# A change to a kernel

A Trainium2 kernel in Tile for eight cores. Each change is traced through the code before it is run; then its result is given, and at the end why.

## The inputs

From the reference program:

~~~python
kernel_name = 'mk_flamingo_gated_d2_seqx_r8_d9e3c0'
~~~

The reference program's inputs, by name, type and shape, before any split over the cores:

~~~text
x: bfloat16 [4, 256, 128]
ctx_1024: bfloat16 [4, 256, 128]
g_xattn: bfloat16 [2]
g_ffn: bfloat16 [2]
L0_xattn_W_q: bfloat16 [128, 128]
L0_xattn_W_k: bfloat16 [128, 128]
L0_xattn_W_v: bfloat16 [128, 128]
L0_xattn_b_v: bfloat16 [128]
L0_xattn_W_o: bfloat16 [128, 128]
L0_xattn_b_o: bfloat16 [128]
L0_ffn_A: bfloat16 [6, 100, 16]
L0_ffn_B: bfloat16 [6, 16, 128]
L0_ffn_w_gate: bfloat16 [128, 6]
L0_ffn_wt_w: bfloat16 [128, 128]
L0_ffn_wt_b: bfloat16 [128]
L0_ffn_wd_w: bfloat16 [128, 128]
L0_ffn_wd_b: bfloat16 [128]
L0_ffn_scale: bfloat16 [1]
L1_xattn_Wq: bfloat16 [128, 512]
L1_xattn_Wk: bfloat16 [128, 512]
L1_xattn_Wv: bfloat16 [128, 512]
L1_xattn_Wo: bfloat16 [512, 128]
L1_xattn_bo: bfloat16 [128]
L1_ffn_W1: bfloat16 [8, 128, 512]
L1_ffn_b1: bfloat16 [8, 512]
L1_ffn_W2: bfloat16 [8, 512, 128]
L1_ffn_b2: bfloat16 [8, 128]
L1_ffn_Wr: bfloat16 [128, 8]
L1_ffn_br: bfloat16 [8]
L1_ffn_gamma: bfloat16 [128]
L1_ffn_beta: bfloat16 [128]
~~~

## The kernel

This version passes the check below.

~~~python
import numpy as np
import ml_dtypes
import concourse.tile as tile
import concourse.bass as bass
from concourse import mybir
from concourse.libnrt import (
    PhysicalAddress,
    get_dma_mask_from_physical,
    logical_to_physical_core_id,
)
F32 = mybir.dt.float32
BF16 = mybir.dt.bfloat16
U32 = mybir.dt.uint32
I32 = mybir.dt.int32
U8 = mybir.dt.uint8
ACT = mybir.ActivationFunctionType
ALU = mybir.AluOpType
AX = mybir.AxisListType
ET = mybir.EngineType
NEG = -1.0e30
LOGEPS = float(np.log(np.finfo(np.float32).eps))
EXPZERO = -87.33654
SUM_LO, SUM_HI = 1.0e-30, 1.0e30
WARM0 = 5
NOK = 128 * (25 + 25 + 1)
def input_shard_spec():
    return {
        "x": (("core_a", "core_b"), None, None),
        "ctx_1024": (("core_a", "core_b"), None, None),
    }
def _consts():
    bf = ml_dtypes.bfloat16
    m = np.full((128, 2, 256), NEG, np.float32)
    key = np.arange(128)[:, None]
    for h in range(2):
        row = 2 * np.arange(128)[None, :] + h
        for kb in range(2):
            kk = key + 128 * kb
            keep = (kk < row) | ((row == 0) & (kk == 0))
            m[:, h, kb * 128:(kb + 1) * 128][keep] = 0.0
    f = np.zeros((128, 24), np.float32)
    for p in range(128):
        f[p, (p % 32) // 8] = 1.0
    f[:, 4] = 1.0
    f[1:, 14] = 1.0
    f[:, 5] = 1e-5
    f[:, 6] = -30.0
    f[:, 8:14] = np.arange(6)[None, :]
    for p in range(96):
        f[p, 16 + p // 16] = 1.0
    return m.astype(bf), f
def kernel(tc, ins, outs):
    nc = tc.nc
    out = outs[0]
    msk_np, f_np = _consts()
    msk_d = nc.inline_tensor(msk_np, name="msk_tab")
    f32c_d = nc.inline_tensor(f_np, name="f32c_tab")
    sp, act, pool = nc.sync, nc.scalar, nc.gpsimd
    ve, pe = nc.vector, nc.tensor
    with (
        tc.tile_pool(name="w", bufs=1) as W,
        tc.tile_pool(name="wk", bufs=2) as K,
        tc.tile_pool(name="psS", bufs=4, space=bass.MemoryType.PSUM) as PS,
        tc.tile_pool(name="psC", bufs=2, space=bass.MemoryType.PSUM) as PC,
        tc.tile_pool(name="psP", bufs=2, space=bass.MemoryType.PSUM) as PP,
        tc.manual_schedule(engines={ET.PE, ET.Activation, ET.DVE, ET.Pool}),
    ):
        def wt(shape, dt, name):
            return W.tile(shape, dt, name=name)
        def load(name, shape, ap, eng, dt=BF16):
            t = wt(shape, dt, "t_" + name)
            eng.dma_start(out=t[:], in_=ap)
            return t
        eps = wt([128, 1], F32, "eps")
        ve.memset(eps[:], 1e-5)
        eps_t = eps[:]
        warm = wt([128, 512], BF16, "warm")
        ve.memset(warm[:], 0.0)
        cst = wt([128, 256], BF16, "cst")
        ones = cst[:, 128:256]
        ident = cst[:, 0:128]
        pool.memset(ones, 1.0)
        pool.affine_select(ident, ones, pattern=[[1, 128]], compare_op=ALU.is_equal, fill=0.0, base=0, channel_multiplier=-1)
        negid = wt([128, 128], BF16, "negid")
        ve.tensor_scalar(negid[:], ident, NEG, None, ALU.mult)
        cen = wt([128, 128], BF16, "cen")
        ve.tensor_scalar(cen[:], ident, -1.0 / 128.0, None, ALU.add)
        xall = load("xall", [128, 2, 128], ins["x"][0].rearrange("(p s) d -> p s d", s=2), sp)
        act.preload_act_table_set("natural_log_exp_and_others")
        ctx = load("ctx", [128, 2, 128], ins["ctx_1024"][0].rearrange("(t p) d -> p t d", p=128), act)
        wk0 = load("wk0", [128, 128], ins["L0_xattn_W_k"][:, :], sp)
        mall = load("mall", [128, 2, 256], msk_d[:, :, :], sp)
        wq0 = load("wq0", [128, 128], ins["L0_xattn_W_q"][:, :], sp)
        fc = load("fc", [128, 24], f32c_d[:, :], sp, F32)
        warm_ps = PC.tile([128, 512], F32, name="warm_ps", tag="c")
        def warmup(n, cols=512):
            for _ in range(n):
                pe.matmul(warm_ps[:, 0:cols], warm[:, 0:128], warm[:, 0:cols], start=True, stop=True)
        def fill(t, n, cols=512):
            for _ in range(n):
                pe.matmul(t[:, 0:cols], warm[:, 0:128], warm[:, 0:cols], start=True, stop=True)
        pid_ve = nc.vector.partition_id()
        h_ve = nc.vector.snap(pid_ve % 2)
        pair_ve = nc.vector.snap(pid_ve // 2)
        warmup(WARM0)
        pid_pe = nc.tensor.partition_id()
        h_pe = nc.tensor.snap(pid_pe % 2)
        warmup(1, 128)
        wv0 = load("wv0", [128, 128], ins["L0_xattn_W_v"][:, :], sp)
        gx = load("gx", [128, 2], ins["g_xattn"][:].unsqueeze(0).to_broadcast([128, 2]), pool)
        gf = load("gf", [128, 2], ins["g_ffn"][:].unsqueeze(0).to_broadcast([128, 2]), pool)
        fA = load("fA", [100, 6, 16], ins["L0_ffn_A"].rearrange("e l r -> l e r"), sp)
        fB = load("fB", [96, 128], ins["L0_ffn_B"].rearrange("e r c -> (e r) c"), sp)
        wdw = load("wdw", [128, 128], ins["L0_ffn_wd_w"][:, :], sp)
        wtw = load("wtw", [128, 128], ins["L0_ffn_wt_w"][:, :], sp)
        wo0 = load("wo0", [128, 128], ins["L0_xattn_W_o"][:, :], sp)
        wg = load("wg", [128, 6], ins["L0_ffn_w_gate"][:, :], sp)
        wk1 = load("wk1", [128, 512], ins["L1_xattn_Wk"][:, :], sp)
        wq1 = load("wq1", [128, 512], ins["L1_xattn_Wq"][:, :], sp)
        wv1 = load("wv1", [128, 512], ins["L1_xattn_Wv"][:, :], sp)
        wo1 = wt([128, 2, 2, 128], BF16, "t_wo1")
        wo1_d = ins["L1_xattn_Wo"].rearrange("(a t b p) d -> t p a b d", a=2, t=2, b=2)
        for t in range(2):
            for a in range(2):
                sp.dma_start(out=wo1[64 * t:64 * t + 64, a], in_=wo1_d[t, :, a])
        w1 = load("w1", [128, 8, 512], ins["L1_ffn_W1"].rearrange("e d f -> d e f"), sp)
        w2 = load("w2", [128, 32, 128], ins["L1_ffn_W2"].rearrange("e (k p) d -> p (e k) d", p=128), sp)
        b1 = load("b1", [4, 8, 128], ins["L1_ffn_b1"].rearrange("e (k f) -> k e f", k=4), sp)
        bdm = fc[0:96, 16:22]
        fsc = load("fsc", [128, 1], ins["L0_ffn_scale"][:].unsqueeze(0).to_broadcast([128, 1]), pool)
        bv0 = load("bv0", [128, 1], ins["L0_xattn_b_v"][:].unsqueeze(1), pool)
        bo0 = load("bo0", [1, 128], ins["L0_xattn_b_o"][:].unsqueeze(0), pool)
        wtb = load("wtb", [128, 1], ins["L0_ffn_wt_b"][:].unsqueeze(1), pool)
        wdb = load("wdb", [1, 128], ins["L0_ffn_wd_b"][:].unsqueeze(0), pool)
        iot = wt([128, 6], U32, "iot")
        V9 = wt([128, 2, 16, 9], BF16, "V9")
        pool.memset(V9[:], 1.0)
        PBt = []
        for g in range(4):
            pb = wt([128, 4, 128], BF16, f"pB{g}")
            pool.memset(pb[:, :, 0:64], 0.0)
            PBt.append(pb)
        bo1 = load("bo1", [128, 128], ins["L1_xattn_bo"][:].unsqueeze(0).to_broadcast([128, 128]), pool)
        wr = load("wr", [128, 8], ins["L1_ffn_Wr"][:, :], pool)
        br = load("br", [1, 8], ins["L1_ffn_br"][:].unsqueeze(0), pool)
        b2 = load("b2", [1, 1024], ins["L1_ffn_b2"].rearrange("e f -> (e f)").unsqueeze(0), pool)
        gam = load("gam", [128, 128], ins["L1_ffn_gamma"][:].unsqueeze(0).to_broadcast([128, 128]), pool)
        bet = load("bet", [128, 128], ins["L1_ffn_beta"][:].unsqueeze(0).to_broadcast([128, 128]), pool)
        lgs = wt([128, 8], F32, "lgs")
        pool.memset(lgs[:], -3.0e38)
        VW = wt([100, 6, 129], BF16, "VW")
        pool.memset(VW[:], 1.0)
        tg = wt([128, 4], F32, "tg")
        fs2 = wt([128, 1], F32, "fs2")
        bo0s = wt([1, 128], BF16, "bo0s")
        wdbs = wt([1, 128], BF16, "wdbs")
        V3 = wt([128, 2, 8, 65], BF16, "V3")
        wo1s = wt([128, 4, 128], BF16, "wo1s")
        bo1s = wt([128, 128], F32, "bo1s")
        oh4 = wt([4, 4, 128], BF16, "oh4")
        every = wt([1, 8, 8], F32, "every")
        gat = wt([128, 4, 2, 128], BF16, "gat")
        wrf = wt([128, 8], F32, "wrf")
        gamf = wt([128, 128], F32, "gamf")
        betf = wt([128, 128], F32, "betf")
        brf = wt([1, 8], F32, "brf")
        onef = wt([1, 128], F32, "onef")
        def pool_after_tg():
            pool.tensor_copy(iot[:], fc[:, 8:14])
            ve.tensor_tensor(fs2[:], fsc[:], tg[:, 2:3], ALU.mult)
            ve.tensor_scalar(bo0s[:], bo0[:], tg[0:1, 0:1], None, ALU.mult)
            ve.tensor_scalar(wdbs[:], wdb[:], fs2[0:1, :], None, ALU.mult)
            pool.memset(V3[:, :, :, 64:65], 1.0)
            pool.memset(gat[:], 0.0)
            pool.tensor_scalar(wo1s[:], wo1[:].rearrange("p a b d -> p (a b) d"), tg[:, 1:2], None, ALU.mult)
        bo1r = wt([1, 128], BF16, "bo1r")
        def pool_mid():
            pool.tensor_scalar(bo1r[:], bo1[0:1, :], tg[0:1, 1:2], None, ALU.mult)
            pool.tensor_scalar(bo1s[:], bo1[:], tg[:, 1:2], None, ALU.mult)
            pool.memset(oh4[:], 1.0)
            pool.affine_select(oh4[:], oh4[:], pattern=[[1, 4], [0, 128]], compare_op=ALU.is_equal, fill=0.0, base=0, channel_multiplier=-1)
            pool.memset(onef[:], 1.0)
        def pool_late():
            pool.tensor_scalar(brf[:], br[:], 0.5, None, ALU.mult)
            pool.tensor_scalar(gamf[:], gam[:], tg[:, 3:4], None, ALU.mult)
            pool.tensor_scalar(betf[:], bet[:], tg[:, 3:4], None, ALU.mult)
        def cc_ps(name, shape=(128, 512), dt=F32):
            return PC.tile(list(shape), dt, name=name, tag="c")
        def pp_ps(name, shape=(128, 512), dt=F32):
            return PP.tile(list(shape), dt, name=name, tag="p")
        def s_ps(name, shape=(128, 512)):
            return PS.tile(list(shape), F32, name=name, tag="s")
        def ln_stats(src, name, hook=None):
            st = K.tile([128, 6], F32, name="st_" + name, tag="st")
            mv = W.tile([128, 2], F32, name="mv_" + name)
            rs = W.tile([128, 1], F32, name="rs_" + name)
            ve.bn_stats(st[:], src)
            ve.bn_aggr(mv[:], st[:])
            act.activation(rs[:], mv[:, 1:2], ACT.Ln, bias=eps_t, scale=1.0)
            act.activation(rs[:], rs[:], ACT.Exp, scale=-0.5)
            if hook:
                hook()
            return mv, rs
        def layernorm(src, name, hook=None):
            mv, rs = ln_stats(src, name, hook)
            xn = K.tile([128, 128], BF16, name="xn_" + name, tag="xn")
            ve.tensor_scalar(xn[:], src, mv[:, 0:1], rs[:], ALU.subtract, ALU.mult)
            return xn, mv, rs
        def to_T(src, name):
            pt = cc_ps("pT_" + name, (128, 128), BF16)
            pe.transpose(pt[:], src, ident)
            t = W.tile([128, 128], BF16, name="T_" + name)
            ve.tensor_copy(t[:], pt[:])
            return t
        def mm_rb(rsb, name):
            rb = cc_ps("rb_" + name)
            pe.matmul(rb[:, 0:128], rsb[:].to_broadcast([128, 128]), ident, start=True, stop=True)
            return rb[:, 0:128]
        sc1 = 1.0 / float(np.sqrt(8.0))
        sc2 = float(128.0 ** -0.5)
        sc3 = 0.125
        chk = wt([128, 25], F32, "chk")
        okc = wt([128, 3], BF16, "okc")
        ctxT_ps = cc_ps("ctxT_ps", (128, 2, 128), BF16)
        for t in range(2):
            pe.transpose(ctxT_ps[:, t, :], ctx[:, t, :], ident)
        xsl = xall[:, bass.ds(h_ve, 1), :].rearrange("p s d -> p (s d)")
        xn1, _, _ = layernorm(xsl, "s1")
        ctxT = wt([128, 256], BF16, "ctxT")
        act.copy(ctxT[:], ctxT_ps[:].rearrange("p t k -> p (t k)"))
        warmup(1, 384)
        xT = to_T(xn1[:], "s1")
        mh = mall[:, bass.ds(h_pe, 1), :]
        mk0 = mh[:, :, 0:64].to_broadcast([128, 4, 64])
        mk1 = mh[:, :, 192:256].to_broadcast([128, 4, 64])
        sA = [s_ps(f"sA{g}", (128, 4, 128)) for g in range(4)]
        def maskA(g):
            pe.matmul(sA[g][:, :, 0:64], ident, mk0, start=True, stop=False, skip_group_check=True)
        kT_ps = pp_ps("kT_ps")
        kT = wt([128, 256], BF16, "kT")
        q4 = wt([128, 4, 128], BF16, "q4")
        pe.matmul(kT_ps[:, 0:256], wk0[:], ctxT[:], start=True, stop=True)
        act.copy(kT[:], kT_ps[:, 0:256])
        maskA(0)
        q_ps = [cc_ps("q_ps0"), pp_ps("q_ps1")]
        for i in range(2):
            pe.matmul(q_ps[i][:, 0:128], wq0[:], xT[:], start=True, stop=True)
        for v in range(2):
            act.activation(q4[:, 2 * v, :], q_ps[0][:, 0:128], ACT.Copy, scale=fc[:, 2 * v:2 * v + 1])
            ve.tensor_scalar(q4[:, 2 * v + 1, :], q_ps[1][:, 0:128], fc[:, 2 * v + 1:2 * v + 2], None, ALU.mult)
        act.activation(tg[:, 0:2], gx[:], ACT.Exp, scale=2.0)
        act.activation(tg[:, 2:4], gf[:], ACT.Exp, scale=2.0)
        for g in range(1, 4):
            maskA(g)
        PA = [wt([128, 4, 128], BF16, f"pA{g}") for g in range(4)]
        for v in range(0, 4, 2):
            for g in range(4):
                r = slice(32 * g, 32 * g + 32)
                pe.matmul(sA[g][:, v:v + 2, :], kT[r, 0:128], q4[r, v:v + 2, :], start=False, stop=True, skip_group_check=True)
        for g in range(4):
            act.activation(PA[g][:], sA[g][:], ACT.Exp, scale=sc1)
        v_ps = pp_ps("v_ps")
        for kb in range(2):
            pe.matmul(v_ps[:, kb * 128:(kb + 1) * 128], ctxT[:, kb * 128:(kb + 1) * 128], wv0[:], start=True, stop=True)
        ve.tensor_copy(V9[:, :, :, 0:8], v_ps[:, 0:256].rearrange("p (k h d) -> p k h d", k=2, h=16))
        xo = wt([128, 128], BF16, "xo")
        ve.tensor_copy(xo[:], xsl)
        ve.tensor_scalar(tg[:], tg[:], 1.0, None, ALU.add)
        ve.reciprocal(tg[:], tg[:])
        ve.tensor_scalar(tg[:], tg[:], -2.0, 1.0, ALU.mult, ALU.add)
        pool_after_tg()
        wgc = wt([128, 6], F32, "wgc")
        aT_ps = pp_ps("aT_ps", (96, 100), BF16)
        pe.transpose(aT_ps[:], fA[:].rearrange("l e r -> l (e r)"), ident[0:100, 0:100])
        aTd = wt([96, 6, 100], BF16, "aTd")
        wdT_ps = cc_ps("wdT_ps", (128, 128), BF16)
        pe.transpose(wdT_ps[:], wdw[:], ident)
        po_ps1 = cc_ps("po")
        fill(po_ps1, 2)
        wdTs = wt([128, 128], BF16, "wdTs")
        wo0s = wt([128, 128], BF16, "wo0s")
        kT3 = wt([128, 4, 256], BF16, "kT3")
        wqT = wt([128, 4, 128], BF16, "wqT")
        G = wt([128, 8, 256], BF16, "G")
        TOK = wt([128, 6, 100], BF16, "TOK")
        ww = wt([128, 128], BF16, "ww")
        AC, VC = act.copy, ve.tensor_copy
        def mm_T(wsrc, c2, nm, alloc=pp_ps):
            k_ps = alloc(f"{nm}{c2}")
            for ci in range(2):
                c = 2 * c2 + ci
                pe.matmul(k_ps[:, ci * 256:(ci + 1) * 256], wsrc[:, c * 128:(c + 1) * 128], ctxT[:], start=True, stop=True)
            return k_ps
        def ev_T(dst, c2, k_ps, ev):
            ev(dst[:, 2 * c2:2 * c2 + 2, :], k_ps[:].rearrange("p (c k) -> p c k", c=2))
        def pc_T(dst, wsrc, c2, nm, ev):
            ev_T(dst, c2, mm_T(wsrc, c2, nm), ev)
        def mm_wqT():
            wqT_ps = pp_ps("wqT_ps", (128, 4, 128))
            for c in range(4):
                pe.matmul(wqT_ps[:, c, :], wq1[:, c * 128:(c + 1) * 128], cen[:], start=True, stop=True)
            return wqT_ps
        def ev_wqT(hf, wqT_ps):
            ve.tensor_copy(wqT[:, 2 * hf:2 * hf + 2], wqT_ps[:, 2 * hf:2 * hf + 2])
        def mm_TOK(hf):
            tk_ps = pp_ps(f"tk_ps{hf}")
            pe.matmul(tk_ps[:, 0:300], fB[:], aTd[:, hf * 3:hf * 3 + 3, :], start=True, stop=True)
            return tk_ps
        def ev_TOK(hf, tk_ps):
            act.copy(TOK[:, hf * 3:hf * 3 + 3, :], tk_ps[:, 0:300].rearrange("p (e l) -> p e l", e=3))
        def mm_VW(hf, vw_ps, es=range(3)):
            for e3 in es:
                e = hf * 3 + e3
                pe.matmul(vw_ps[:, e3, :], TOK[:, e, :], ww[:], start=(e3 == 0), stop=False, skip_group_check=True)
                pe.matmul(vw_ps[:, e3, :], wtb[:].to_broadcast([128, 100]), wdTs[:], start=False, stop=True, skip_group_check=True)
        def ev_VW(hf, vw_ps):
            act.activation(VW[:, hf * 3:hf * 3 + 3, 0:128], vw_ps[:], ACT.Copy, scale=fc[0:100, 14:15])
        def mm_G(i, alloc=pp_ps):
            g_ps = alloc(f"g_ps{i}")
            r = slice(64 * (i % 2), 64 * (i % 2) + 64)
            for ci in range(2):
                c = 2 * (i // 2) + ci
                pe.matmul(g_ps[:, ci * 256:(ci + 1) * 256], wqT[r, c, :], kT3[r, c, :], start=True, stop=True)
            return g_ps
        def ev_G(c, g_ps, ev):
            ev(G[:, 2 * c:2 * c + 2, :], g_ps[:].rearrange("p (t k) -> p t k", t=2))
        def mm_V(kb):
            v_ps = s_ps(f"v3_ps{kb}")
            pe.matmul(v_ps[:], ctxT[:, kb * 128:(kb + 1) * 128], wv1[:], start=True, stop=True)
            return v_ps
        def ev_V(kb, v_ps, ev):
            ev(V3[:, kb, :, 0:64], v_ps[:].rearrange("p (h d) -> p h d", h=8))
        po1 = po_ps1[:, 0:144].rearrange("p (h d) -> p h d", h=16)
        def pv(P, kb, gs):
            for g in gs:
                for v in range(4):
                    h = 4 * g + v
                    pe.matmul(po1[:, h, :], P[g][:, v, :], V9[:, kb, h, :], start=(kb == 0 and h == 0), stop=(kb == 1), skip_group_check=True)
        for g in range(4):
            t = s_ps(f"sB{g}", (128, 4, 64))
            r = slice(32 * g, 32 * g + 32)
            pe.matmul(t[:], ident, mk1, start=True, stop=False, skip_group_check=True)
            pe.matmul(t[:], kT[r, 128:256], q4[r, :, 64:128], start=False, stop=True, skip_group_check=True)
            act.activation(PBt[g][:, :, 64:128], t[:], ACT.Exp, scale=sc1)
            if g == 1:
                pv(PA, 0, (0, 1))
            if g == 2:
                ve.tensor_scalar(wdTs[:], wdT_ps[:], fs2[:], None, ALU.mult)
                ve.tensor_scalar(wo0s[:], wo0[:], tg[:, 0:1], None, ALU.mult)
                ve.tensor_tensor(aTd[:], aT_ps[:].unsqueeze(1).to_broadcast([96, 6, 100]), bdm.unsqueeze(2).to_broadcast([96, 6, 100]), ALU.mult)
        pv(PA, 0, (2,))
        ww_ps = s_ps("ww_ps")
        pe.matmul(ww_ps[:, 0:128], wtw[:], wdTs[:], start=True, stop=True)
        pe.matmul(ww_ps[:, 128:134], cen[:], wg[:], start=True, stop=True, skip_group_check=True)
        ve.tensor_copy(wgc[:], ww_ps[:, 128:134])
        pv(PA, 0, (3,))
        pv(PBt, 1, range(4))
        act.copy(ww[:], ww_ps[:, 0:128])
        for hf in range(2):
            ev_TOK(hf, mm_TOK(hf))
        k30 = mm_T(wk1, 0, "k3_ps", cc_ps)
        ev_T(kT3, 0, k30, AC)
        vws = [s_ps(f"vw_ps{hf}", (128, 3, 128))[0:100] for hf in range(2)]
        def s1_tail(po, z):
            fast = not z
            rec = K.tile([128, 16], F32, name="rec1" + z)[:] if z else chk[:, 0:16]
            ve.reciprocal(rec, po[:, :, 8])
            at = K.tile([128, 16, 8], BF16, name="at1" + z)
            ve.tensor_tensor(at[:], po[:, :, 0:8], rec.unsqueeze(2).to_broadcast([128, 16, 8]), ALU.mult)
            w_ps = s_ps("w_ps" + z)
            x1T_ps = s_ps("x1T_ps" + z)
            pt = cc_ps("pT_at1" + z, (128, 128), BF16)
            pe.matmul(w_ps[:, 0:128], ident, xo[:], start=True, stop=False)
            pe.matmul(w_ps[:, 0:128], ones[0:1, :], bo0s[:], start=False, stop=False)
            pe.transpose(pt[:], at[:].rearrange("p h d -> p (h d)"), ident)
            pe.matmul(x1T_ps[:, 0:128], xo[:], ident, start=True, stop=False)
            pe.matmul(x1T_ps[:, 0:128], bo0s[:], ones[0:1, :], start=False, stop=False)
            if fast:
                vws.append(mm_wqT())
            atT = W.tile([128, 128], BF16, name="T_at1" + z)
            ve.tensor_scalar(atT[:], pt[:], bv0[:], None, ALU.add)
            pe.matmul(w_ps[:, 0:128], atT[:], wo0s[:], start=False, stop=True)
            pe.matmul(x1T_ps[:, 0:128], wo0s[:], atT[:], start=False, stop=True)
            x1T = W.tile([128, 128], F32, name="x1T" + z)
            act.copy(x1T[:], x1T_ps[:, 0:128])
            if fast:
                mm_VW(0, vws[0])
            return w_ps[:, 0:128], x1T_ps, x1T
        x1s = s1_tail(po1, "")
        groups = [list(range(8))]
        with tc.collective(replica_groups=groups, shared_outs=[every[:], gat[:]], sems=2) as cc:
            acc0 = wt([128, 128], F32, "acc0")
            wr_ps = []
            def stage2(x1s, z):
                fast = not z
                x1p, x1T_ps, x1T = x1s
                rt = K.tile([128, 3], F32, name="rt" + z)
                def rt_ops(mv2, rs2):
                    pool.tensor_tensor(rt[:, 0:1], rs2[:], tg[:, 2:3], ALU.mult)
                    pool.tensor_scalar(rt[:, 1:2], mv2[:, 0:1], rt[:, 0:1], -1.0, ALU.mult, ALU.mult)
                    pool.tensor_scalar(rt[:, 2:3], rt[:, 0:1], 1.0, None, ALU.add)
                def argmax(lg_ps):
                    ve.tensor_copy(lgs[:, 0:6], lg_ps[:, 0:6])
                    mx8 = K.tile([128, 8], F32, name="mx8" + z)
                    ix8 = K.tile([128, 8], U32, name="ix8" + z)
                    ve.max(mx8[:], lgs[:])
                    ve.max_index(ix8[:], mx8[:], lgs[:])
                    return ix8
                def mask(ix8):
                    mkE = K.tile([128, 6], BF16, name="mkE" + z)
                    ve.tensor_tensor(mkE[:], iot[:], ix8[:, 0:1].to_broadcast([128, 6]), ALU.not_equal)
                    return mkE
                def mm_d(d_ps, es):
                    for e in es:
                        pe.matmul(d_ps[:, 0:129], PT2[:, e, :], VW[:, e, :], start=(e == 0), stop=(e == 5))
                def gate(z):
                    lg_ps = cc_ps("lg_ps" + z)
                    pe.matmul(lg_ps[:, 0:6], x1T[:], wgc[:], start=True, stop=True)
                    return lg_ps
                PT2 = K.tile([100, 6, 128], BF16, name="PT2" + z)
                s2h = []
                if fast:
                    st = K.tile([128, 6], F32, name="st_s2", tag="st")
                    mv2 = wt([128, 2], F32, "mv_s2")
                    nmu = wt([128, 1], BF16, "nmu")
                    rs2 = wt([128, 1], F32, "rs_s2")
                    rsb = wt([128, 1], BF16, "rsb_s2")
                    ve.bn_stats(st[:], x1p)
                    ve.bn_aggr(mv2[:], st[:])
                    act.activation(rs2[:], mv2[:, 1:2], ACT.Ln, bias=eps_t, scale=1.0)
                    act.activation(rsb[:], rs2[:], ACT.Exp, scale=-0.5)
                    ve.tensor_scalar(nmu[:], mv2[:, 0:1], -1.0, None, ALU.mult)
                    ev_wqT(0, vws[2])
                    lg_ps = gate("")
                    mm_VW(1, vws[1], (0,))
                    pe.matmul(x1T_ps[:, 0:128], nmu[:].to_broadcast([128, 128]), ident, start=False, stop=True, skip_group_check=True)
                    mm_VW(1, vws[1], (1, 2))
                    x1c = wt([128, 128], BF16, "x1c")
                    act.copy(x1c[:], x1T_ps[:, 0:128])
                    act.activation(rs2[:], rs2[:], ACT.Exp, scale=-0.5)
                    rt_ops(mv2, rs2)
                    pool_mid()
                    rb = mm_rb(rsb, "s2")
                    x2f = s_ps("s2_0")
                    ev_VW(0, vws[0])
                    ev_VW(1, vws[1])
                    g0 = mm_G(0)
                    ix8 = argmax(lg_ps)
                    x2T = W.tile([128, 128], BF16, name="T_s2")
                    ve.tensor_tensor(x2T[:], x1c[:], rb, ALU.mult)
                    mkE = mask(ix8)
                    for hf in range(2):
                        s2f = x2f if hf == 0 else s_ps(f"s2_{hf}")
                        s2 = s2f[0:100, 0:384].rearrange("p (e l) -> p e l", e=3)
                        for e3 in range(3):
                            pe.matmul(s2[:, e3, :], TOK[:, hf * 3 + e3, :], x2T[:], start=(e3 == 0), stop=False, skip_group_check=True)
                        for e3 in range(3):
                            e = hf * 3 + e3
                            pe.matmul(s2[:, e3, :], mkE[:, e:e + 1].to_broadcast([128, 100]), negid[:], start=False, stop=(e3 == 2), skip_group_check=True)
                        act.activation(PT2[:, hf * 3:hf * 3 + 3, :], s2, ACT.Exp, bias=fc[0:100, 6:7], scale=sc2)
                    ev_G(0, g0, VC)
                    ev_wqT(1, vws[2])
                    base1 = K.tile([128, 128], F32, name="base1")
                    ve.tensor_scalar(base1[:], x1p, rt[:, 2:3], rt[:, 1:2], ALU.mult, ALU.add)
                    k31 = mm_T(wk1, 1, "k3_ps")
                    dx_ps = cc_ps("dx_ps")
                    pe.matmul(dx_ps[:, 0:128], ones[0:1, :], wdbs[:], start=True, stop=False)
                    pe.matmul(dx_ps[:, 0:128], x2T[:], wdTs[:], start=False, stop=True)
                    pe.matmul(dx_ps[:, 128:136], cen[:], wr[:], start=True, stop=True, skip_group_check=True)
                    wr_ps.append(dx_ps)
                    d_ps = s_ps("d_ps")
                    mm_d(d_ps, range(6))
                    ev_T(kT3, 1, k31, AC)
                    ev_G(1, mm_G(1), AC)
                    base2 = K.tile([128, 128], F32, name="base2")
                    ve.tensor_tensor(base2[:], dx_ps[:, 0:128], base1[:], ALU.add)
                else:
                    xn2, mv2, rs2 = layernorm(x1p, "s2" + z)
                    rt_ops(mv2, rs2)
                    base1 = K.tile([128, 128], F32, name="base1" + z)
                    act.activation(base1[:], x1p, ACT.Identity, bias=rt[:, 1:2], scale=rt[:, 2:3])
                    x2T = to_T(xn2[:], "s2" + z)
                    mkE = mask(argmax(gate(z)))
                    dx_ps = cc_ps("dx_ps" + z)
                    pe.matmul(dx_ps[:, 0:128], ones[0:1, :], wdbs[:], start=True, stop=False)
                    pe.matmul(dx_ps[:, 0:128], x2T[:], wdTs[:], start=False, stop=True)
                    m2 = K.tile([128, 3], F32, name="m2" + z)
                    for hf in range(2):
                        s2 = s_ps(f"s2_{hf}" + z)[:, 0:300].rearrange("p (e l) -> p e l", e=3)
                        pe.matmul(s2, x2T[:], TOK[:, hf * 3:hf * 3 + 3, :], start=True, stop=False)
                        pe.matmul(s2, negid[:], mkE[:, hf * 3:hf * 3 + 3].unsqueeze(2).to_broadcast([128, 3, 100]), start=False, stop=True)
                        ve.tensor_reduce(m2[:, hf:hf + 1], s2, op=ALU.max, axis=AX.XY)
                        s2h.append(s2)
                    ve.tensor_tensor(m2[:, 2:3], m2[:, 0:1], m2[:, 1:2], ALU.max)
                    ve.tensor_scalar(m2[:, 2:3], m2[:, 2:3], -sc2, None, ALU.mult)
                    P2 = K.tile([128, 6, 100], BF16, name="P2" + z)
                    for hf in range(2):
                        act.activation(P2[:, hf * 3:hf * 3 + 3, :], s2h[hf], ACT.Exp, bias=m2[:, 2:3], scale=sc2)
                    for hf in range(2):
                        tp = pp_ps(f"tp2_{hf}" + z, (128, 3, 128), BF16)
                        for e3 in range(3):
                            pe.transpose(tp[0:100, e3, :], P2[:, hf * 3 + e3, :], ident)
                        ve.tensor_copy(PT2[:, hf * 3:hf * 3 + 3, :], tp[0:100, :, :])
                if not fast:
                    d_ps = s_ps("d_ps" + z)
                    mm_d(d_ps, range(6))
                rec2 = K.tile([128, 1], F32, name="rec2" + z)[:] if z else chk[:, 16:17]
                ve.reciprocal(rec2, d_ps[:, 128:129])
                x2 = W.tile([128, 128], F32, name="x2" + z)
                if fast:
                    ve.scalar_tensor_tensor(x2[:], d_ps[:, 0:128], rec2, base2[:], ALU.mult, ALU.add)
                    pool.tensor_tensor(acc0[:], x2[:], bo1s[:], ALU.add)
                    dd = K.tile([128, 128], F32, name="dd")
                    pool.tensor_tensor(dd[:], x2[:], base1[:], ALU.subtract)
                    lim = K.tile([128, 2], F32, name="lim")
                    pool.tensor_scalar(lim[:, 0:1], tg[:, 2:3], -80.0, None, ALU.mult)
                    pool.tensor_tensor(lim[:, 1:2], lim[:, 0:1], lim[:, 0:1], ALU.mult)
                    pool.tensor_tensor(dd[:], dd[:], dd[:], ALU.mult)
                    n = 64
                    while n:
                        pool.tensor_tensor(dd[:, 0:n], dd[:, 0:n], dd[:, n:2 * n], ALU.add)
                        n //= 2
                    pool.tensor_scalar(okc[:, 2:3], dd[:, 0:1], lim[:, 1:2], None, ALU.is_le)
                else:
                    dx = K.tile([128, 128], F32, name="dx" + z)
                    ve.tensor_copy(dx[:], dx_ps[:, 0:128])
                    dd = K.tile([128, 128], F32, name="dd" + z)
                    ve.scalar_tensor_tensor(dd[:], d_ps[:, 0:128], rec2, dx[:], ALU.mult, ALU.add)
                    lim = K.tile([128, 3], F32, name="lim" + z)
                    ve.tensor_scalar(lim[:, 0:1], tg[:, 2:3], 0.0, 2.0, ALU.is_ge, ALU.mult)
                    ve.tensor_scalar(lim[:, 0:1], lim[:, 0:1], -1.0, None, ALU.add)
                    ve.tensor_tensor(lim[:, 1:2], lim[:, 0:1], tg[:, 2:3], ALU.mult)
                    ve.tensor_scalar(lim[:, 1:2], lim[:, 1:2], EXPZERO, None, ALU.mult)
                    gm = K.tile([128, 128], U8, name="gm" + z)
                    ve.tensor_scalar(gm[:], dd[:], lim[:, 0:1], lim[:, 1:2], ALU.mult, ALU.is_lt)
                    le = K.tile([128, 128], F32, name="le" + z)
                    ve.memset(le[:], LOGEPS)
                    ve.tensor_scalar(le[:], le[:], tg[:, 2:3], None, ALU.mult)
                    ve.copy_predicated(dd[:], gm[:], le[:])
                    ve.tensor_tensor(x2[:], dd[:], base1[:], ALU.add)
                return x2
            x2 = stage2(x1s, "")
            x3 = wt([128, 128], F32, "x3")
            fli = wt([1, 1], I32, "fli")
            x3T4 = wt([128, 128], F32, "x3T4")
            yr = wt([128, 8], F32, "yr")
            yrs = []
            def router_rows(z):
                yr_ps = pp_ps("yr_ps" + z)
                pe.matmul(yr_ps[:, 0:8], x3T4[:], wrf[:], start=True, stop=True)
                return yr_ps
            okt = K.tile([128, 25], BF16, name="okt")
            okt2 = K.tile([128, 25], BF16, name="okt2")
            pool_late()
            def stage3(x2, z):
                fast = not z
                if z:
                    pool.tensor_tensor(acc0[:], x2[:], bo1s[:], ALU.add)
                if fast:
                    g2 = mm_G(2)
                    v30 = mm_V(0)
                    v31 = mm_V(1)
                    x2b = wt([128, 128], BF16, "x2b")
                    act.copy(x2b[:], x2[:])
                    st = K.tile([128, 6], F32, name="st_s3", tag="st")
                    mv3 = wt([128, 2], F32, "mv_s3")
                    rsb3 = wt([128, 1], BF16, "rsb_s3")
                    ve.bn_stats(st[:], x2[:])
                    ve.bn_aggr(mv3[:], st[:])
                    ve.tensor_scalar(wrf[:], wr_ps[0][:, 128:136], 1.0 / 256.0, None, ALU.mult)
                    act.activation(mv3[:, 1:2], mv3[:, 1:2], ACT.Ln, bias=eps_t, scale=1.0)
                    act.activation(rsb3[:], mv3[:, 1:2], ACT.Exp, scale=-0.5)
                    s30 = s_ps("s3_0", (128, 2, 2, 128))
                    s30f = s30[:].rearrange("p a b c -> p (a b c)")
                    x2T_ps = cc_ps("x2T_ps", (128, 128), BF16)
                    pe.transpose(x2T_ps[:], x2b[:], ident)
                    g3 = mm_G(3)
                    x2c = wt([128, 128], BF16, "x2c")
                    ve.tensor_copy(x2c[:], x2T_ps[:])
                    rb3 = mm_rb(rsb3, "s3")
                    fill(s30f, 1)
                    x3T = W.tile([128, 128], BF16, name="T_s3")
                    ve.tensor_tensor(x3T[:], x2c[:], rb3, ALU.mult)
                    ev_V(0, v30, AC)
                    ev_V(1, v31, AC)
                    ev_G(2, g2, VC)
                    ev_G(3, g3, VC)
                else:
                    xn3, _, _ = layernorm(x2[:], "s3" + z)
                    x3T = to_T(xn3[:], "s3" + z)
                P3 = []
                if fast:
                    def scores3(hp):
                        s3 = s30 if hp == 0 else s33 if hp == 3 else s_ps(f"s3_{hp}", (128, 2, 2, 128))
                        for hi in range(2):
                            for kb in range(2):
                                pe.matmul(s3[:, hi, kb, :], G[:, 2 * hp + hi, kb * 128:(kb + 1) * 128], x3T[:], start=True, stop=True)
                        p3 = K.tile([128, 2, 2, 128], BF16, name=f"p3_{hp}", tag=f"p3_{hp}")
                        act.activation(p3[:], s3[:], ACT.Exp, scale=sc3)
                        P3.append(p3)
                    scores3(0)
                    scores3(1)
                    scores3(2)
                    s33 = s_ps("s3_3", (128, 2, 2, 128))
                xa_ps = s_ps("xa_ps" + z)
                ons = []
                def mm_o3(hp):
                    if fast:
                        p3 = P3[hp]
                        rec3 = chk[:, 17 + 2 * hp:19 + 2 * hp]
                    else:
                        p3 = K.tile([128, 2, 2, 128], BF16, name=f"p3_{hp}" + z, tag="p3" + z)
                        rec3 = K.tile([128, 2], F32, name=f"rec3_{hp}" + z, tag="rec3" + z)[:]
                        s3 = s_ps(f"s3_{hp}" + z, (128, 2, 256))
                        for hi in range(2):
                            pe.matmul(s3[:, hi, :], x3T[:], G[:, 2 * hp + hi, :], start=True, stop=True)
                        m3 = K.tile([128, 2], F32, name=f"m3_{hp}" + z, tag="m3" + z)
                        ve.tensor_reduce(m3[:], s3[:], op=ALU.max, axis=AX.X)
                        ve.tensor_scalar(m3[:], m3[:], -sc3, None, ALU.mult)
                        pq = K.tile([128, 2, 256], BF16, name=f"pq3_{hp}" + z, tag="pq3" + z)
                        for hi in range(2):
                            act.activation(pq[:, hi, :], s3[:, hi, :], ACT.Exp, bias=m3[:, hi:hi + 1], scale=sc3)
                        tp = pp_ps(f"tp3_{hp}" + z, (128, 2, 2, 128), BF16)
                        for hi in range(2):
                            for kb in range(2):
                                pe.transpose(tp[:, hi, kb, :], pq[:, hi, kb * 128:(kb + 1) * 128], ident)
                        ve.tensor_copy(p3[:], tp[:])
                    o3 = (s_ps if hp % 2 else cc_ps)(f"o3_{hp}" + z)[:, 0:130].rearrange("p (h d) -> p h d", h=2)
                    for hi in range(2):
                        h = 4 * (hp // 2) + hp % 2 + 2 * hi
                        for kb in range(2):
                            pe.matmul(o3[:, hi, :], p3[:, hi, kb, :], V3[:, kb, h, :], start=(kb == 0), stop=(kb == 1))
                    on = K.tile([128, 2, 64], BF16, name=f"on_{hp}" + z, tag=f"on_{hp}")
                    ve.reciprocal(rec3, o3[:, :, 64])
                    ve.tensor_tensor(on[:], o3[:, :, 0:64], rec3.unsqueeze(2).to_broadcast([128, 2, 64]), ALU.mult)
                    ons.append(on)
                def mm_tr(hp):
                    pt = pp_ps(f"pT_o3_{hp}" + z, (128, 128), BF16)
                    pe.transpose(pt[:], ons[hp][:].rearrange("p h d -> p (h d)"), ident)
                    oT = K.tile([128, 128], BF16, name=f"oT_{hp}" + z, tag=f"oT_{hp}")
                    (AC if fast and hp in (1, 2) else VC)(oT[:], pt[:])
                    return oT
                def mm_xa(hp, oT):
                    pe.matmul(xa_ps[:, 0:128], oT[:], wo1s[:, hp, :], start=(hp == 0), stop=(hp == 3))
                def mm_xT(hps):
                    for hp in hps:
                        pe.matmul(xT_ps[:, 0:128], wo1s[:, hp, :], oTs[hp][:], start=False, stop=(hp == 3))
                oTs = []
                mm_o3(0)
                if fast:
                    scores3(3)
                mm_o3(1)
                oTs.append(mm_tr(0))
                mm_o3(2)
                oTs.append(mm_tr(1))
                if fast:
                    xT_ps = s_ps("xT_ps")
                mm_o3(3)
                if fast:
                    hold = cc_ps("hold")
                    fill(hold, 1)
                mm_xa(0, oTs[0])
                mm_xa(1, oTs[1])
                oTs.append(mm_tr(2))
                if fast:
                    ve.tensor_scalar(okt[:], chk[:], SUM_LO, None, ALU.is_ge, ALU.add, accum_out=okc[:, 0:1])
                    ve.tensor_scalar(okt2[:], chk[:], SUM_HI, None, ALU.is_le, ALU.add, accum_out=okc[:, 1:2])
                    pe.matmul(xT_ps[:, 0:128], ident, x2c[:], start=True, stop=False)
                    pe.matmul(xT_ps[:, 0:128], bo1r[:], ones[0:1, :], start=False, stop=False)
                oTs.append(mm_tr(3))
                mm_xa(2, oTs[2])
                if fast:
                    mm_xT(range(3))
                mm_xa(3, oTs[3])
                if fast:
                    mm_xT((3,))
                    act.copy(x3T4[:], xT_ps[:, 0:128])
                ve.tensor_tensor(x3[:], acc0[:], xa_ps[:, 0:128], ALU.add)
                if fast:
                    ok_ps = cc_ps("ok_ps")
                    for i in range(3):
                        pe.matmul(ok_ps[0:1, 0:1], okc[:, i:i + 1], ones[:, 0:1], start=(i == 0), stop=(i == 2))
                    act.copy(fli[:], ok_ps[0:1, 0:1])
                    fill(hold, 1)
                    yrs.append(router_rows(""))
                return x3
            stage3(x2, "")
            xn4 = wt([128, 128], BF16, "xn4")
            xn4f = wt([128, 128], F32, "xn4f")
            x4T = wt([128, 128], BF16, "x4T")
            xb = wt([128, 128], F32, "xb")
            lrow = wt([1, 8], F32, "lrow")
            mv4 = wt([128, 2], F32, "mv_s4")
            rs4 = wt([128, 1], F32, "rs_s4")
            ln4 = wt([128, 1], F32, "ln_s4")
            def stage4_stats(z):
                st = K.tile([128, 6], F32, name="st_s4" + z, tag="st")
                ve.bn_stats(st[:], x3[:])
                ve.bn_aggr(mv4[:], st[:])
                flag = None
                if not z:
                    flag = nc.values_load(fli[0:1, 0:1], min_val=0, max_val=NOK)
                    act.copy(yr[:], yrs[0][:, 0:8])
                act.activation(ln4[:], mv4[:, 1:2], ACT.Ln, bias=eps_t, scale=1.0)
                if z:
                    x3b = K.tile([128, 128], BF16, name="x3b" + z)
                    act.copy(x3b[:], x3[:])
                    pt = cc_ps("pT_x3" + z, (128, 128), BF16)
                    pe.transpose(pt[:], x3b[:], ident)
                    act.copy(x3T4[:], pt[:])
                    act.copy(yr[:], router_rows(z)[:, 0:8])
                return flag
            flag = stage4_stats("")
            with tc.If(flag < NOK):
                z = "_r"
                s1 = s_ps("s1" + z)
                for kb in range(2):
                    pe.matmul(s1[:, kb * 128:(kb + 1) * 128], mh[:, 0, kb * 128:(kb + 1) * 128], ident, start=True, stop=True)
                mq = K.tile([128, 256], F32, name="mq" + z)
                ve.tensor_copy(mq[:], s1[:, 0:256])
                po_sb = K.tile([128, 16, 9], F32, name="po_sb" + z)
                with tc.For_i(0, 4, 1) as v:
                    qv = K.tile([128, 128], BF16, name="qv" + z)
                    ve.tensor_copy(qv[:], q4[:, bass.ds(v, 1), :].rearrange("p o k -> p (o k)"))
                    vv = K.tile([128, 2, 4, 9], BF16, name="vv" + z)
                    for kb in range(2):
                        ve.tensor_copy(vv[:, kb], V9[:, kb].rearrange("p (g v) d -> p v g d", g=4)[:, bass.ds(v, 1), :, :].rearrange("p o g d -> p (o g) d"))
                    po_ps = cc_ps("po" + z)[:, 0:36].rearrange("p (g d) -> p g d", g=4)
                    for g in range(4):
                        r = slice(32 * g, 32 * g + 32)
                        s1b = s_ps(f"s1b_{g}" + z)
                        pe.matmul(s1b[:, 0:256], qv[r, :], kT[r, :], start=True, stop=True)
                        sm = K.tile([128, 256], F32, name=f"sm1_{g}" + z, tag="sm1" + z)
                        ve.tensor_tensor(sm[:], mq[:], s1b[:, 0:256], ALU.add)
                        m1 = K.tile([128, 1], F32, name=f"m1_{g}" + z, tag="m1" + z)
                        ve.tensor_reduce(m1[:], sm[:], op=ALU.max, axis=AX.X)
                        ve.tensor_scalar(m1[:], m1[:], -sc1, None, ALU.mult)
                        pq = K.tile([128, 256], BF16, name=f"pq1_{g}" + z, tag="pq1" + z)
                        act.activation(pq[:], sm[:], ACT.Exp, bias=m1[:], scale=sc1)
                        tp = pp_ps(f"tp1_{g}" + z, (128, 2, 128), BF16)
                        for kb in range(2):
                            pe.transpose(tp[:, kb, :], pq[:, kb * 128:(kb + 1) * 128], ident)
                        pt1 = K.tile([128, 2, 128], BF16, name=f"pt1_{g}" + z, tag="pt1" + z)
                        ve.tensor_copy(pt1[:], tp[:])
                        for kb in range(2):
                            pe.matmul(po_ps[:, g, :], pt1[:, kb, :], vv[:, kb, g, :], start=(kb == 0), stop=(kb == 1))
                    ve.tensor_copy(po_sb[:].rearrange("p (g v) d -> p v g d", g=4)[:, bass.ds(v, 1), :, :].rearrange("p o g d -> p (o g) d"), po_ps)
                po = po_sb[:]
                x1r = s1_tail(po, z)
                x2r = stage2(x1r, z)
                stage3(x2r, z)
                stage4_stats(z)
            act.activation(rs4[:], ln4[:], ACT.Exp, scale=-0.5)
            lr_ps = pp_ps("lr_ps")
            pe.matmul(lr_ps[0:1, 0:8], rs4[:], yr[:], start=True, stop=True)
            ve.tensor_tensor(lrow[:], lr_ps[0:1, 0:8], brf[:], ALU.add)
            act.preload_act_table_set("gelu_and_others")
            inc = cc.remote_dma_broadcast_einops(every[:], lrow[:], remote_sem=cc.sems[0], repeat="R p f -> S p R f")
            ve.tensor_scalar(xn4[:], x3[:], mv4[:, 0:1], rs4[:], ALU.subtract, ALU.mult)
            h0_ps = s_ps("h_ps0", (128, 4, 128))
            h0f = h0_ps[:].rearrange("p b r -> p (b r)")
            fill(h0f, 3)
            pt = cc_ps("pT_s4", (128, 128), BF16)
            pe.transpose(pt[:], xn4[:], ident)
            ve.tensor_copy(x4T[:], pt[:])
            ve.tensor_scalar(xn4f[:], x3[:], mv4[:, 0:1], rs4[:], ALU.subtract, ALU.mult)
            pool.tensor_tensor(xb[:], betf[:], x3[:], ALU.add)
            cc.wait_inc(cc.sems[0], inc, acquire=[every[:]])
            fill(h0f, 4)
            ev = every[:].rearrange("p (a b) f -> p a b f", b=2)[:, bass.ds(pair_ve, 1), :, :]
            lg4 = K.tile([1, 8], F32, name="lg4")
            ve.tensor_tensor(lg4[:], ev[:, 0, 0, :], ev[:, 0, 1, :], ALU.add)
            m4 = K.tile([1, 8], F32, name="m4")
            i4 = K.tile([1, 8], U32, name="i4")
            ve.max(m4[:], lg4[:])
            ve.max_index(i4[:], m4[:], lg4[:])
            w1f = w1[:].rearrange("p e f -> p (e f)")
            w2f = w2[:].rearrange("p k d -> p (k d)")
            es, hs, hT = [], [], []
            _, es = nc.values_load_multi_w_load_instructions(i4[0:1, 0:2], engines=(ET.PE,), min_val=0, max_val=7, skip_runtime_bounds_check_because="max_index over 8 logits")
            b1f = b1[:].rearrange("k e f -> k (e f)")
            for k in range(2):
                e = es[k]
                h_ps = h0_ps if k == 0 else s_ps(f"h_ps{k}", (128, 4, 128))
                pe.matmul(h_ps[:], b1f[:, bass.ds(e * 128, 128)], oh4[:], start=True, stop=False, skip_group_check=True)
                for blk in range(4):
                    pe.matmul(h_ps[:, blk, :], w1f[:, bass.ds(e * 512 + blk * 128, 128)], x4T[:], start=False, stop=(blk == 3), skip_group_check=True)
                hs.append(h_ps)
                hT.append(K.tile([128, 4, 128], BF16, name=f"hT{k}"))
            z4 = K.tile([1, 8], F32, name="z4")
            ve.tensor_scalar(z4[:], m4[:], m4[:, 0:1], None, ALU.subtract)
            th = K.tile([1, 8], F32, name="th")
            act.activation(th[:], z4[:], ACT.Tanh, scale=0.5)
            dn = K.tile([1, 8], F32, name="dn")
            ve.tensor_scalar(dn[:], th[:], -1.0, 1.0, ALU.mult, ALU.add)
            ve.reciprocal(dn[:], dn[:])
            ex = K.tile([1, 8], F32, name="ex")
            zs = K.tile([1, 1], F32, name="zs")
            ve.scalar_tensor_tensor(ex[:], th[:], 1.0, dn[:], ALU.add, ALU.mult, accum_out=zs[:])
            ve.reciprocal(zs[:], zs[:])
            pd = K.tile([1, 1], F32, name="pd")
            ve.tensor_scalar(pd[:], ex[:, 0:1], ex[:, 1:2], zs[:], ALU.subtract, ALU.mult)
            act.activation(hT[0][:], hs[0][:], ACT.Gelu)
            th2 = K.tile([1, 1], F32, name="th2")
            act.activation(th2[:], pd[:], ACT.Tanh, scale=0.5)
            for q in range(2):
                act.activation(hT[1][:, 2 * q:2 * q + 2], hs[1][:, 2 * q:2 * q + 2], ACT.Gelu)
            cw = K.tile([1, 2], F32, name="cw")
            ve.tensor_scalar(cw[:, 0:1], th2[:], 0.5, 0.5, ALU.mult, ALU.add)
            ve.tensor_scalar(cw[:, 1:2], th2[:], -0.5, 0.5, ALU.mult, ALU.add)
            y = None
            for k in range(2):
                e = es[k]
                o_ps = cc_ps(f"o_ps{k}", (128, 128))
                pe.matmul(o_ps[:], ones[0:1, :], b2[0:1, bass.ds(e * 128, 128)], start=True, stop=False)
                for blk in range(4):
                    pe.matmul(o_ps[:], hT[k][:, blk, :], w2f[:, bass.ds(e * 512 + blk * 128, 128)], start=False, stop=(blk == 3))
                if k == 0:
                    cw_ps = pp_ps("cw_ps")
                    pe.matmul(cw_ps[:, 0:2], onef[:], cw[:], start=True, stop=True)
                    cwb = K.tile([128, 2], F32, name="cwb")
                    ve.tensor_copy(cwb[:], cw_ps[:, 0:2])
                yk = K.tile([128, 128], F32, name=f"y{k}")
                ve.scalar_tensor_tensor(yk[:], o_ps[:], cwb[:, k:k + 1], xn4f[:] if k == 0 else y[:], ALU.mult, ALU.add)
                y = yk
            pl5 = act.preload_act_table_set("natural_log_exp_and_others")
            mv5, rs5 = ln_stats(y[:], "s5")
            yg = K.tile([128, 128], F32, name="yg")
            ve.scalar_tensor_tensor(yg[:], y[:], mv5[:, 0:1], gamf[:], ALU.subtract, ALU.mult)
            ot = wt([128, 128], BF16, "ot")
            ve.scalar_tensor_tensor(ot[:], yg[:], rs5[:], xb[:], ALU.mult, ALU.add)
            for arm in tc.SwitchCoreId([ET.Pool], n=512):
                rank = arm.logical % 8
                root = arm.logical - rank
                dphys = logical_to_physical_core_id(root, arm.node_id_4, trn_type="TRN2")
                pa = PhysicalAddress.from_phys(dphys)
                mask = get_dma_mask_from_physical(arm.pa.phys, dphys)
                cc.remote_dma(gat[:, rank // 2, rank % 2, :], ot[:], remote_sem=cc.sems[1], pid=pa.pnc, routing_id=pa.rid, dma_engine_mask=mask)
                if rank == 0:
                    tot = 0
                    for r in range(8):
                        sphys = logical_to_physical_core_id(root + r, arm.node_id_4, trn_type="TRN2")
                        tot += bin(get_dma_mask_from_physical(sphys, dphys)).count("1")
                    cc.wait_inc(cc.sems[1], tot, acquire=[gat[:]])
        ov = out.rearrange("b (p s) d -> p b (s d)", s=2)
        gv = gat[:].rearrange("p b s d -> p b (s d)")
        sp.dma_start(out=ov, in_=gv)
~~~

## The check

Each version is built for the chip and then run in the instruction-level simulator with its race detector on. The run must end, and the outputs must be finite and agree with the reference within bounds. A version can fail by a data race, a semaphore race, a deadlock, NaN or inf, wrong values, a read of memory that it has not written, or a refusal by the build. The simulator fills memory that was never written with NaN and refuses most reads of bytes that still belong to an earlier tile. Tile gives a tile its slot at its first write; tiles of one tag take their slots in the order in which the code first writes them, while other ready work may be reordered; a deadlock over slots is found when the kernel is built.

## Change 1, to the kernel above

~~~diff
--- before.py
+++ after.py
@@ -545,6 +545,7 @@
             x3T4 = wt([128, 128], F32, "x3T4")
             yr = wt([128, 8], F32, "yr")
             yrs = []
+            b1_pss = []
             def router_rows(z):
                 yr_ps = pp_ps("yr_ps" + z)
                 pe.matmul(yr_ps[:, 0:8], x3T4[:], wrf[:], start=True, stop=True)
@@ -683,6 +684,10 @@
                     act.copy(fli[:], ok_ps[0:1, 0:1])
                     fill(hold, 1)
                     yrs.append(router_rows(""))
+                    b1_ps = pp_ps("b1_ps", (128, 8, 4), BF16)
+                    for e in range(8):
+                        pe.transpose(b1_ps[:, e, :], b1[:, e, :], ident[0:4, 0:4])
+                    b1_pss.append(b1_ps)
                 return x3
             stage3(x2, "")
             xn4 = wt([128, 128], BF16, "xn4")
@@ -690,6 +695,8 @@
             x4T = wt([128, 128], BF16, "x4T")
             xb = wt([128, 128], F32, "xb")
             lrow = wt([1, 8], F32, "lrow")
+            b1c = wt([128, 32], F32, "b1c")
+            b1s = wt([128, 2, 4], F32, "b1s")
             mv4 = wt([128, 2], F32, "mv_s4")
             rs4 = wt([128, 1], F32, "rs_s4")
             ln4 = wt([128, 1], F32, "ln_s4")
@@ -701,6 +708,7 @@
                 if not z:
                     flag = nc.values_load(fli[0:1, 0:1], min_val=0, max_val=NOK)
                     act.copy(yr[:], yrs[0][:, 0:8])
+                    ve.tensor_copy(b1c[:], b1_pss[0][:].rearrange("p e k -> p (e k)"))
                 act.activation(ln4[:], mv4[:, 1:2], ACT.Ln, bias=eps_t, scale=1.0)
                 if z:
                     x3b = K.tile([128, 128], BF16, name="x3b" + z)
@@ -777,18 +785,20 @@
             w1f = w1[:].rearrange("p e f -> p (e f)")
             w2f = w2[:].rearrange("p k d -> p (k d)")
             es, hs, hT = [], [], []
-            _, es = nc.values_load_multi_w_load_instructions(i4[0:1, 0:2], engines=(ET.PE,), min_val=0, max_val=7, skip_runtime_bounds_check_because="max_index over 8 logits")
-            b1f = b1[:].rearrange("k e f -> k (e f)")
+            z4 = K.tile([1, 8], F32, name="z4")
+            ve.tensor_scalar(z4[:], m4[:], m4[:, 0:1], None, ALU.subtract)
+            _, es = nc.values_load_multi_w_load_instructions(i4[0:1, 0:2], engines=(ET.PE, ET.DVE), min_val=0, max_val=7, skip_runtime_bounds_check_because="max_index over 8 logits")
             for k in range(2):
                 e = es[k]
                 h_ps = h0_ps if k == 0 else s_ps(f"h_ps{k}", (128, 4, 128))
-                pe.matmul(h_ps[:], b1f[:, bass.ds(e * 128, 128)], oh4[:], start=True, stop=False, skip_group_check=True)
                 for blk in range(4):
-                    pe.matmul(h_ps[:, blk, :], w1f[:, bass.ds(e * 512 + blk * 128, 128)], x4T[:], start=False, stop=(blk == 3), skip_group_check=True)
+                    pe.matmul(h_ps[:, blk, :], w1f[:, bass.ds(e * 512 + blk * 128, 128)], x4T[:], start=True, stop=True)
+                ve.tensor_copy(b1s[:, k, :], b1c[:, bass.ds(e * 4, 4)])
                 hs.append(h_ps)
                 hT.append(K.tile([128, 4, 128], BF16, name=f"hT{k}"))
-            z4 = K.tile([1, 8], F32, name="z4")
-            ve.tensor_scalar(z4[:], m4[:], m4[:, 0:1], None, ALU.subtract)
+            def gelu(k, blks):
+                for blk in blks:
+                    act.activation(hT[k][:, blk, :], hs[k][:, blk, :], ACT.Gelu, bias=b1s[:, k, blk:blk + 1], scale=1.0)
             th = K.tile([1, 8], F32, name="th")
             act.activation(th[:], z4[:], ACT.Tanh, scale=0.5)
             dn = K.tile([1, 8], F32, name="dn")
@@ -800,11 +810,11 @@
             ve.reciprocal(zs[:], zs[:])
             pd = K.tile([1, 1], F32, name="pd")
             ve.tensor_scalar(pd[:], ex[:, 0:1], ex[:, 1:2], zs[:], ALU.subtract, ALU.mult)
-            act.activation(hT[0][:], hs[0][:], ACT.Gelu)
+            gelu(0, range(4))
+            gelu(1, range(2))
             th2 = K.tile([1, 1], F32, name="th2")
             act.activation(th2[:], pd[:], ACT.Tanh, scale=0.5)
-            for q in range(2):
-                act.activation(hT[1][:, 2 * q:2 * q + 2], hs[1][:, 2 * q:2 * q + 2], ACT.Gelu)
+            gelu(1, range(2, 4))
             cw = K.tile([1, 2], F32, name="cw")
             ve.tensor_scalar(cw[:, 0:1], th2[:], 0.5, 0.5, ALU.mult, ALU.add)
             ve.tensor_scalar(cw[:, 1:2], th2[:], -0.5, 0.5, ALU.mult, ALU.add)
~~~

### Trace

1. The diff, hunk by hunk.
 - `b1_pss = []`: a Python list.
 - End of the fast part of `stage3`: a tile `b1_ps` of (128, 8, 4) BF16 under PSUM tag "p" (pool `psP`, two slots), and eight `pe.transpose` of `b1[:, e, :]`.
 - `b1c` [128, 32] F32 and `b1s` [128, 2, 4] F32 in pool `w`: 128 + 32 bytes per partition.
 - `stage4_stats("")`: a VectorE copy from `b1_ps` to `b1c`.
 - Experts: `z4` moves up, the index load gains `ET.DVE`, the bias matmul with `oh4` goes, the block matmuls become `start=True, stop=True`, and a VectorE copy fills `b1s`.
 - The Gelus are split per block with a bias operand, `th2` falls between them, and the two old Gelu sites go.

2. Layout of the bias. `b1` is loaded as "e (k f) -> k e f" with k=4, so `b1[k, e, f]` holds b1[e, 128k+f]. The transpose of `b1[:, e, :]` ([4, 128]) gives `b1_ps[f, e, k]`. Flattened "p e k -> p (e k)", column 4e+k of `b1c` holds b1[e, 128k+f] on partition f. Then `b1s[:, k, :]` takes `b1c[:, bass.ds(e * 4, 4)]`, in which position blk holds b1[e, 128·blk+f].
 The removed matmul added sum over j of `b1f[j, e*128+f] * oh4[j, blk, r]`, and `oh4` is one where j equals blk, so it was the same number at [f, blk, r]. For e=0 the columns are 0..3, for e=3 they are 12..15, for e=7 they are 28..31 of 32. Values and bounds agree.

3. Are the transposes legal? The input is [4, 128] BF16 at partition 0, the identity is `ident[0:4, 0:4]`, and the output is [128, 4] BF16, matching the input's dtype. The Trainium skill's page on PSUM says that a 2-byte transpose writes pairs of slots as one aligned word and clears the bank's bits. Each output here has four elements (even) and starts at 8e bytes: 0, 8, ..., 56. Every pair is an aligned word, so each element lands at its own address. Clearing bits eight times does no harm, since a 2-byte transpose never accumulates and no open group shares this bank: a PSUM tile is padded to a bank. All 64 bytes per partition are written before `ve.tensor_copy(b1c[:], ...)` reads them. A VectorE read of BF16 from PSUM is allowed at element alignment, and the output is F32 in SBUF.

4. Do the two "p" slots run into a cycle? The first writes near this point come in the order pT_o3_0, pT_o3_1, pT_o3_2, pT_o3_3, yr_ps, b1_ps. `yr_ps` needs the slot of pT_o3_2, freed by the ScalarE copy to oT_2; `b1_ps` needs that of pT_o3_3, freed by the VectorE copy to oT_3. Both copies come earlier in program order on their engines and wait only for their own transposes.
 Next, `yr_ps` is freed by `act.copy(yr[:], yrs[0][:, 0:8])` and `b1_ps` by the new VectorE copy, both before `with tc.If(flag < NOK)`. The rescue branch's `tp1_*`, `tp2_*`, `tp3_*` and its router tile thus find both slots freeable, and so do `lr_ps` and `cw_ps` on the path that skips the branch. No cycle over slots.

5. Can VectorE block PE, or the reverse, around the new copy? VectorE's order is bn_stats, bn_aggr, the load of `fli`, then the copy to `b1c`. `fli` needs `ok_ps`, which needs `okc` from earlier VectorE and Pool work. The transposes sit on PE after the router matmul, which needs `x3T4` (ScalarE) and `wrf` (earlier VectorE). PE waits for nothing later on VectorE. The DMA for `b1` sits behind `w1` and `w2` on SP's queue, but none of those loads depends on a compute result. The chain ends.

6. Is `b1c` written on both paths? The copy is under `if not z`, and `stage4_stats("")` runs before and outside the If. The branch's `stage4_stats(z)` has z="_r" and skips it. So `b1c` is filled once on each path, and `b1_pss[0]` exists because the fast `stage3(x2, "")` appended it.

7. The index load on two engines. `i4` is written by `ve.max_index` and now read into registers on VectorE as well as PE. Could VectorE's sequencer read it before `max_index` lands? The Trainium skill's VectorE page warns that program order on that engine does not make a read after write safe, so a wait is needed. Tile tracks the write to `i4` and derives the waits, with engines and their sequencers as separate clocks. The kernel also holds the same shape already: `act.copy(fli[:], ...)` is followed by a `values_load` of `fli` without an engine list, whose flag drives an If across engines, ScalarE among them. The load is outside any critical section, so the dependency is tracked.
 `e * 4` is used only on VectorE and `e * 512 + blk * 128` only on PE, both listed. `min_val=0, max_val=7` bounds the slices at 32 for `b1c` and 4096 for `w1f`, which is 8·512 wide.

8. The matmuls with `start=True, stop=True`. Each block is one matmul over K=128 into 128 columns of a 2 KiB bank. The second block's first flag clears bits over the whole bank; does that lose block 0? The PSUM page says that bits are cleared and not data, and no later matmul accumulates into block 0. So blocks 0..3 keep their products. The old fills in `h0_ps` are overwritten by the four blocks, which cover columns 0..511. Dropping the bias matmul leaves no accumulating matmul without an opener.

9. PE against ScalarE in one bank. `gelu(0, range(4))` comes after all eight block matmuls in the code. Could Gelu of block 0 start while PE writes block 3 of the same bank? Tile serialises same-bank accesses of two engines within a tensor, so that Gelu waits for the last `h_ps` write of its own bank. No PE write to either bank follows: the next PE work goes to `o_ps0` under tag "c". The collision is closed by that ordering.

10. Gelu operands. `b1s[:, k, blk:blk+1]` is a [128, 1] F32 SBUF pointer, the form that ScalarE's bias takes; the input is F32 PSUM and the output is BF16 SBUF. The instruction computes func(scale*in + bias), so the bias enters before Gelu as it did in PSUM. BF16 to F32 is exact. Coverage of `hT`: k=0 blocks 0..3; k=1 blocks 0, 1, then 2, 3. All eight are written before the `o_ps` matmuls read them.

11. Cross-engine order at the end. VectorE: z4, index load, the two copies to `b1s`, then dn (waits for `th`), ..., pd. ScalarE: th (waits for z4), Gelu 0, Gelu 1 blocks 0..1, th2 (waits for pd), Gelu 1 blocks 2..3. VectorE waits only for `th`, ahead of every Gelu, and the Gelus wait for `b1s`, ahead of dn. No loop. The two `b1s` copies write bytes 0..15 and 16..31, disjoint. `z4` is still written after `m4` and before `th`.

12. `oh4` is still written by Pool but no longer read, so no wait hangs on it.

13. Weighing. No fault was met. The riskiest new access is the VectorE register load of `i4` with the dynamic read of `b1c`; it is closed by the tracked write `ve.max_index(i4[:], m4[:], lg4[:])` and by the bound 7·4+4 = 32. Remaining doubt lies in builder rules that the lines do not show. The forecast is a pass.

Verdict before the run: it passes the check (chance of passing: 90 in 100).

### Result

The version passed the check.

## Why change 1 passed

A near version deadlocked:

~~~text
concourse.bass_interp.DeadlockException: Deadlock detected!
Tile tp1_0_r_750 (needed by I-716, BassTileConditionalBlock from kernel.py::721) is waiting for a slot of tag 'p' of pool 'psP' (bufs=2); only 1 of that tag's slots is held (by b1_ps_678), but this control-flow block can't start until as many are free as its body uses.
If the tiles on a line above must be live at the same time, raise bufs= for their tag or give some of them another tag.
Core 0, ins I-1054, InstActivation from kernel.py::760 deadlocked waiting for instruction I-1045, InstActivation from kernel.py::711 to complete in instruction I-1054
[cut]
~~~

From that version to this one:

~~~diff
--- before.py
+++ after.py
@@ -709,4 +709,5 @@
                     flag = nc.values_load(fli[0:1, 0:1], min_val=0, max_val=NOK)
                     act.copy(yr[:], yrs[0][:, 0:8])
+                    ve.tensor_copy(b1c[:], b1_pss[0][:].rearrange("p e k -> p (e k)"))
                 act.activation(ln4[:], mv4[:, 1:2], ACT.Ln, bias=eps_t, scale=1.0)
                 if z:
@@ -771,5 +772,4 @@
             pe.transpose(pt[:], xn4[:], ident)
             ve.tensor_copy(x4T[:], pt[:])
-            ve.tensor_copy(b1c[:], b1_pss[0][:].rearrange("p e k -> p (e k)"))
             ve.tensor_scalar(xn4f[:], x3[:], mv4[:, 0:1], rs4[:], ALU.subtract, ALU.mult)
             pool.tensor_tensor(xb[:], betf[:], x3[:], ALU.add)
~~~

The place that could most easily have broken is tag "p" of `psP`, which has two slots. `pp_ps("b1_ps", (128, 8, 4), BF16)` holds one of them from its first write until its last reader. The rescue block under `with tc.If(flag < NOK)` writes tiles of that tag too, such as `tp1_0_r`.

The rule comes from the message: the block "can't start until as many are free as its body uses".

The line that keeps it right is `ve.tensor_copy(b1c[:], b1_pss[0][:].rearrange("p e k -> p (e k)"))`, placed under `if not z` in `stage4_stats`. `flag = stage4_stats("")` runs before the If, so the only reader of `b1_ps` stands ahead of the block. The other slot, that of `yr_ps`, is freed by `act.copy(yr[:], yrs[0][:, 0:8])`, also before it.

In the near version the same copy stood after `ve.tensor_copy(x4T[:], pt[:])`, past the If. The block waited for the slot "held (by b1_ps_678)", and the copy that would release it came after the block in VectorE's order under `tc.manual_schedule`. Neither could move. The ScalarE instructions named below that are likely only stalled behind the block.

The values hold as well: column 4e+k of `b1c` is b1[e, 128k+f], and the largest slice ends at 7·4+4 = 32.

On a chip. No chip run of this version is shown, and a pass in the simulator leaves that open.

The trace in hindsight. The forecast was right. Step 4 decided it: it walks the two "p" slots and notes that the new copy frees `b1_ps` "before `with tc.If(flag < NOK)`", which is exactly what the near version lacked.

Step 12 is false where it says `oh4` is "no longer read": `pool.affine_select(oh4[:], oh4[:], ...)` in `pool_mid` still reads it. Only the PE read is gone, so what stands of the conclusion is that no other engine waits on it.

The result settles step 13's doubt about unseen builder rules for this version, and, in the simulator, step 7's tracking of the VectorE load of `i4`.

Steps 7 and 9 rest on Tile's general tracking, not on a printed wait.

To carry over. To carry over: when a change adds a PSUM tile before a Tile `If` whose body does not use that tile, and `tc.manual_schedule` fixes the order of the reader's engine, check that the tile's last reader also stands before the `If` whenever the block's body needs all the slots of that tile's tag.
